# A change to a kernel

A Trainium2 kernel in raw Bass. Each change is traced through the code before it is run; then its result is given, and at the end why.

## The inputs

The reference program's inputs, by name, type and shape:

~~~text
x: float32 [8, 512, 512]
ctx_768: float32 [8, 512, 384]
L0_xattn_Wv: float32 [256, 512]
L0_xattn_bv: float32 [256]
L0_xattn_Wt: float32 [256, 384]
L0_xattn_bt: float32 [256]
L0_ffn_w1: float32 [2048, 512]
L0_ffn_conv_w: float32 [2048, 1, 3]
L0_ffn_conv_b: float32 [2048]
L0_ffn_w2: float32 [512, 2048]
L1_xattn_w_q: float32 [512, 512]
L1_xattn_b_q: float32 [512]
L1_xattn_w_k: float32 [384, 512]
L1_xattn_b_k: float32 [512]
L1_xattn_w_v: float32 [384, 512]
L1_xattn_b_v: float32 [512]
L1_xattn_w_o: float32 [512, 512]
L1_xattn_b_o: float32 [512]
L1_ffn_W_r: float32 [512, 512]
L1_ffn_W_k: float32 [512, 512]
L1_ffn_W_v: float32 [512, 512]
L1_ffn_mu_r: float32 [512]
L1_ffn_mu_k: float32 [512]
~~~

## The kernel

This version passes the check below. Parts that the changes do not touch are left out, as marked.

~~~python
from contextlib import ExitStack
import numpy as np
import concourse.bass as bass
from concourse import mybir
F32 = mybir.dt.float32
F16 = mybir.dt.float16
BF16 = mybir.dt.bfloat16
ALU = mybir.AluOpType
ACT = mybir.ActivationFunctionType
AX = mybir.AxisListType
P = 128
B, S, D = 8, 512, 512
DC, H0, F = 384, 256, 2048
NH, DH = 16, 32
TT = S // P
KD, KC, KH, KF = D // P, DC // P, H0 // P, F // P
NG = 4
EPS_LN = 1e-5
EPS_DEN = 1e-8
ROUND = 1.5 * 2.0 ** 23
# ... lines 21 to 23 left out
class Tally:
    def __init__(self, sem, per, by=1, base=0):
        self.sem, self.per, self.by, self.base = sem, per, by, base
    def count(self, b, k):
        return b * (self.per * self.by) + k * self.by + 1 + self.base
    def wait(self, eng, b, k):
        n = self.count(b, k)
        if isinstance(n, int) and n <= 1 + self.base:
            return
# ... lines 33 to 43 stand in the diff
        "cl p qkf qkh qkl vp V mx red mT mrow sc ex pv sum dn av rc an ab ah al o res bo part xf xh xl", 1) | each(
        "shq0 shk0 shq1 shk1 shq2 shk2 shq3 shk3 md0 md1 md2 md3", 1)
    m = each("hi lo raw", 0) | norm(1) | each("zf", 1 + TT) | each("zth ztl", TT) | each("zT0 zT1 zT2 zT3", 2 * 16) | each("part xf xh xl", 1 + KD) | each(
        "kp kf kk kh kl rp r vp y x out", 1)
    return dict(a=a, f=f, s=s, m=m)
AGAIN = (("s", "m0", "mv"), ("m", "zth", "w"), ("m", "ztl", "y"), ("m", "zT0", "add"), ("m", "zT1", "dot"),
         ("m", "zT2", "st"), ("m", "zT3", "z"))
def program(nc, x_d, ctx_d, wv_d, bv_d, wt_d, bt_d, w1_d, cw_d, cb_d, w2_d,
            wq_d, bq_d, wk_d, bk_d, wvv_d, bvv_d, wo_d, bo_d, wr_d, wkk_d, wvo_d, mur_d, muk_d, out_d):
    with ExitStack() as ctx:
        X = ctx.enter_context(nc.sbuf_tensor("X", [P, B * TT * D], F32))
        ident = ctx.enter_context(nc.sbuf_tensor("ident", [P, P], F32))
        ones = ctx.enter_context(nc.sbuf_tensor("ones", [P, P], F32))
        mhalf = ctx.enter_context(nc.sbuf_tensor("mhalf", [P, TT], F32))
        pairs = [ctx.enter_context(nc.psum_tensor(f"bank{i}", [P, 2, 512], F32)) for i in range(4)]
        banks = [pairs[i // 2][:, i % 2, :] for i in range(8)]
        def tile(b, q):
            return X[:, bass.ds(b * (TT * D) + q * D, D)]
        again = {(stage, name) for stage, name, _ in AGAIN}
        sems = {stage: {n: ctx.enter_context(nc.semaphore(f"{stage}_{n}")) for n in names if (stage, n) not in again}
                for stage, names in starts().items()}
        for stage, name, first in AGAIN:
            sems[stage][name] = sems["a"][first]
        env = dict(nc=nc, X=X, ident=ident, ones=ones, mhalf=mhalf, banks=banks, pairs=pairs, tile=tile, sems=sems)
# ... lines 68 to 74 stand in the diff
                   cf=cx[:, 0:2 * KC * S].bitcast(F32).rearrange("p (c s) -> p c s", s=S),
                   ch=rows_of(cx, 2 * KC, 3 * KC), cl=rows_of(cx, 3 * KC, 4 * KC),
                   z=env["wkv"][:, 0:2 * TT * D].bitcast(F32).rearrange("p (q d) -> p q d", d=D))
        with ExitStack() as ffn:
            raw = [ffn.enter_context(nc.sbuf_tensor(n, [P, k], F32))
                   for n, k in (("w1raw", KD * F + 4 * KH * S), ("w2raw", KD * F))]
            fm = lambda n, shape, dt=F32: ffn.enter_context(nc.sbuf_tensor("f_" + n, shape, dt))
            env.update(w1q=raw[0][:, 0:KD * F // 2].bitcast(F16), cb=fm("cb", [P, KF]), cwm=fm("cwm", [P, 3 * KF]),
                       am=fm("am", [P, TT]), s1=fm("s1", [P, TT]), rs1=fm("rs1", [P, TT]),
                       wm=fm("wm", [P, 2]), wr=fm("wr", [P, 2]), nround=fm("nround", [P, 1]), round_c=fm("round", [P, 1]))
            f_sem = lambda n: sems["f"][n]
            f_tally = lambda n, per: Tally(f_sem(n), per)
            env.update(f=dict(st=fm("st", [P, TT, 6]), mv=fm("mv", [P, TT, 2]), ve=fm("ve", [P, TT]),
                              rstd=fm("rstd", [P, TT]), z=env["z"]),
                       f_am=f_tally("am", 3), f_r1=f_tally("r1", TT), f_r2=f_tally("r2", TT))
# ... lines 90 to 97 stand in the diff
        if value:
            e.sem_inc(env["sems"][stage][n], value)
def norm_tools(env, a, sem, tally, load=None, parts=False):
    nc, X, tile = env["nc"], env["X"], env["tile"]
    st, mv, ve, rstd, z = a["st"], a["mv"], a["ve"], a["rstd"], a["z"]
    s_st, s_mv, s_ve, s_rstd, s_z, s_T = (tally(n, per) for n, per in
                                          (("st", TT), ("mv", TT), ("ve", 1), ("rstd", 1), ("z", TT), ("T", KD)))
    def stats(e, b, q):
        if load is not None and q == 0:
            load.wait(e, b, 1)
        e.bn_stats(st[:, q, :], tile(b, q)).then_inc(s_st.sem, 1)
    def moments(e, b):
        for q in range(TT):
            s_st.wait(e, b, q + 1)
            e.bn_aggr(mv[:, q, :], st[:, q, :]).then_inc(s_mv.sem, 1)
    def normalise(e, b, tiles=range(TT)):
        if 0 in tiles:
            s_rstd.wait(e, b, 1)
            s_T.wait(e, b, 0)
        for q in tiles:
            e.tensor_scalar(z[:, q, :], tile(b, q), mv[:, q, 0:1], rstd[:, q:q + 1],
                            ALU.subtract, ALU.mult).then_inc(s_z.sem, 1)
# ... lines 120 to 124 left out
    def pool(e, b):
        s_mv.wait(e, b, TT)
        s_z.wait(e, b, 0)
        e.tensor_scalar(ve[:, :], mv[:, :, 1], EPS_LN, None, ALU.add).then_inc(s_ve.sem, 1)
        s_ve.wait(e, b, 1)
        e.tensor_tensor(rstd[:, :], ve[:, :], env["mhalf"][:, :], ALU.pow).then_inc(s_rstd.sem, 1)
    def chunk(e, b, c, bank, src=None):
# ... lines 132 to 142 left out
def load_split(items, s_raw, s_hi, s_lo):
    def sync(e, which=range(len(items))):
        for n in which:
            src, stage, hi, lo = items[n]
            e.dma_start(stage.rearrange("p (c n) -> p c n", n=src.shape[2]), src).then_inc(s_raw[n], 16)
    def scalar(e, which=range(len(items))):
        for n in which:
            src, stage, hi, lo = items[n]
            e.wait_ge(s_raw[n], 16)
            e.activation(hi, stage, ACT.Copy, scale=WS).then_inc(s_hi, 1)
    def vector(e, which=range(len(items))):
        for n in which:
            src, stage, hi, lo = items[n]
            e.wait_ge(s_hi, n + 1)
            e.scalar_tensor_tensor(lo, stage, WS, hi, ALU.mult, ALU.subtract).then_inc(s_lo, 1)
# ... lines 158 to 161 left out
def cosine_attention(env, x_d, ctx_d, wv_d, bv_d, wt_d, bt_d, raw, w1_d, w2_d, cw_d, cb_d):
    nc, X, tile, banks, ident, ones = (env[k] for k in ("nc", "X", "tile", "banks", "ident", "ones"))
    with ExitStack() as ctx:
        sb = lambda n, shape, dt=F32: ctx.enter_context(nc.sbuf_tensor("a_" + n, shape, dt))
        sem = lambda n: env["sems"]["a"][n]
        a = dict(st=sb("st", [P, TT, 6]), mv=sb("mv", [P, TT, 2]), ve=sb("ve", [P, TT]), rstd=sb("rstd", [P, TT]),
                 z=env["z"])
        zh, zl, cf, ch, cl = (env[k] for k in ("zh", "zl", "cf", "ch", "cl"))
        wvh, wvl = sb("wvh", [P, KD * H0], F16), sb("wvl", [P, KD * H0], F16)
        wth, wtl = sb("wth", [P, KC * H0], F16), sb("wtl", [P, KC * H0], F16)
        bias = sb("bias", [P, 2 * KH])
        stage = raw[0][:, KD * F:]
        pf, sq = (stage[:, k * 2 * KH * S:(k + 1) * 2 * KH * S].rearrange("p (m s) -> p m s", s=S) for k in range(2))
        ph, pl = (env["rows_of"](env["wq"], k * 2 * KH, (k + 1) * 2 * KH) for k in range(2))
        nt, nmr = sb("nt", [P, S]), sb("nmr", [P, TT])
# ... lines 177 to 179 left out
        cw = sb("cw", [P, 3 * KF])
        am, s1, rs1, s_am, s_r1, s_r2 = (env[k] for k in ("am", "s1", "rs1", "f_am", "f_r1", "f_r2"))
        cb, cwm, wm, wr, w1q, nround, round_c = (env[k] for k in ("cb", "cwm", "wm", "wr", "w1q", "nround", "round_c"))
        PARTS = (4, 8)
        wsum, totals = sb("wsum", [P, sum(PARTS)]), sb("total", [P, 2])
        SUMS = {1: ((0, 0), (0, 1)), 2: ((0, 2), (0, 3)), 4: ((1, 0),), 5: ((1, 1), (1, 2)), 6: ((1, 3), (1, 4)),
                B - 1: ((1, 5), (1, 6), (1, 7))}
        QUANT, STATS_AT = {3: 0, 4: 1, 5: 2, 6: 3}, 3
# ... lines 188 to 193 stand in the diff
        s_ch, s_cl = tally("ch", 1), tally("cl", 1)
        s_proj, s_pf, s_sq = tally("proj", 2 * KH), tally("pf", 2 * KH), tally("sq", 2 * KH)
        s_ph, s_pl = tally("ph", 2 * KH), tally("pl", 2 * KH)
        s_norm, s_root, s_rec = tally("norm", 2), tally("root", 2), tally("rec", 2)
        s_nmr = tally("nmr", 2)
        s_wp, s_wm, s_wt = (sem(n) for n in ("wp", "wm", "wt"))
        s_dot, s_w, s_y, s_add = tally("dot", TT), tally("w", TT), tally("y", TT), tally("add", TT)
        order = [*range(KH, 2 * KH), *range(KH)]
        stats, moments, normalise, ln_p, chunk, ln_t, s_T, s_z, s_rstd = norm_tools(env, a, sem, tally, s_x, parts=True)
        f_stats, f_moments, f_normalise, f_ln_p, f_chunk, _, f_T, f_z, f_rstd = \
            env["f_norm"]
        ws, wa, wvec = load_split([
            (wt_d.rearrange("(c p) n -> p c n", p=P), stage[:, KD * H0:(KD + KC) * H0], wth[:, :], wtl[:, :]),
            (wv_d.rearrange("(c p) n -> p c n", p=P), stage[:, 0:KD * H0], wvh[:, :], wvl[:, :])],
            s_raw, s_hi, s_lo)
        def steps(e, step):
            for b in range(B):
                step(b, b == B - 1)
# ... lines 212 to 219 stand in the diff
            e.dma_start(bias[:, 0:KH], bv_d).then_inc(s_bias, 16)
            e.dma_start(bias[:, KH:2 * KH], bt_d).then_inc(s_bias, 16)
# ... lines 222 to 224 left out
            def body(b):
                s_x.wait(e, b, 0)
                e.dma_start(X[:, bass.ds(b * (TT * D), TT * D)].rearrange("p (q d) -> p q d", d=D),
                            x_d[bass.ds(b * S, S), :].rearrange("(q p) d -> p q d", p=P)).then_inc(s_x.sem, 16)
                s_cl.wait(e, b, 0)
                e.dma_start(cf[:, :, :], ctx_d[bass.ds(b * DC, DC), :].rearrange("(c p) s -> p c s", p=P))\
# ... lines 231 to 233 left out
        def _(e):
            e.memset(ident[:, :], 0.0).then_inc(s_const, 1)
            e.memset(ones[:, :], 1.0).then_inc(s_const, 1)
            e.memset(env["mhalf"][:, :], -0.5).then_inc(s_const, 1)
            e.wait_ge(s_const, 3)
            e.affine_select(out=ident[:, :], in_=ident[:, :], compare_op=ALU.not_equal, fill=1.0,
                            base=0, pattern=[[-1, P]], channel_multiplier=1).then_inc(s_const, 1)
            e.memset(nround[:, :], -ROUND).then_inc(s_const, 1)
            e.memset(round_c[:, :], ROUND).then_inc(s_const, 1)
            def context(b):
                s_ch.wait(e, b, 1)
                e.tensor_tensor(cl[:, :, :], cf[:, :, :], ch[:, :, :], ALU.subtract).then_inc(s_cl.sem, 1)
            def split(b, i):
                m = order[i]
                if i == 0:
# ... lines 249 to 256 stand in the diff
                s_rstd.wait(e, b, 1)
                e.tensor_tensor(nmr[:, :], mv[:, :, 0], rstd[:, :], ALU.mult).then_inc(s_nmr.sem, 1)
# ... lines 259 to 265 stand in the diff
                split(b, 1)
                if not last:
                    ln_p(e, b + 1)
                    centre(b + 1)
                split(b, 2)
                split(b, 3)
                if not last:
# ... lines 273 to 279 stand in the diff
            def high(b, c):
                s_proj.wait(e, b, 0)
                s_T.wait(e, b, c + 1)
                e.activation(zh[:, c, :], T[c][:, :], ACT.Copy).then_inc(s_zh.sem, 1)
            def project(b, i):
# ... lines 285 to 290 left out
                e.activation(pf[:, m, :], bank[:, :], ACT.Identity, bias=bias[:, m:m + 1], scale=1 / WS)\
# ... lines 292 to 296 left out
                e.activation(ph[:, m, :], pf[:, m, :], ACT.Copy).then_inc(s_ph.sem, 1)
# ... lines 298 to 300 left out
            def normalised(b, q):
                s_nmr.wait(e, b, 2)
                s_T.wait(e, b, 0)
                e.activation(z[:, q, :], tile(b, q), ACT.Identity, bias=nmr[:, q:q + 1], scale=rstd[:, q:q + 1])\
                    .then_inc(s_z.sem, 1)
            def context(b):
                s_cf.wait(e, b, 1)
                s_proj.wait(e, b, KH - 2 * KH)
                e.activation(ch[:, :, :], cf[:, :, :], ACT.Copy).then_inc(s_ch.sem, 1)
# ... lines 310 to 313 left out
            def root_v(b):
                s_norm.wait(e, b, 2)
# ... lines 316 to 326 stand in the diff
                e.activation(z[:, q, :], z[:, q, :], ACT.Copy, scale=s1[:, q:q + 1], bias=ROUND)\
                    .then_inc(s_r1.sem, 1)
# ... lines 329 to 335 stand in the diff
                e.activation(zh[:, c, :], T[c][:, :], ACT.Copy).then_inc(s_zh.sem, 1)
            e.wait_ge(s_const, 6)
            for n, (r, src) in enumerate(zip(raw, (w1_d, w2_d))):
                e.dma_start(r[:, 0:KD * F].rearrange("p (c n) -> p c n", n=src.shape[1]),
                            src.rearrange("(c p) n -> p c n", p=P)).then_inc(s_raw[n], 16)
            def step(b, last):
# ... lines 342 to 344 left out
                if not last:
                    context(b + 1)
                    normalised(b + 1, 0)
                    normalised(b + 1, 1)
# ... lines 349 to 364 left out
        def _(e):
            def low(b, c):
                s_zh.wait(e, b, c + 1)
                e.tensor_tensor(zl[:, c, :], T[c][:, :], zh[:, c, :], ALU.subtract).then_inc(s_zl.sem, 1)
# ... lines 369 to 387 left out
            def quantised(i):
                piece = raw[0][:, i * F:(i + 1) * F]
                e.wait_ge(s_ws, PARTS[0])
                e.tensor_scalar(piece, piece, wr[:, 0:1], 1.0, ALU.mult, ALU.min).then_inc(s_wt, 1)
                e.wait_ge(s_wt, 2 * i + 1)
                e.tensor_scalar(piece, piece, -1.0, ROUND, ALU.max, ALU.add).then_inc(s_wt, 1)
            def token_scales():
                f_z.wait(e, 0, TT)
                e.tensor_reduce(am[:, :], z[:, :, :], AX.X, ALU.max, apply_absolute_value=True).then_inc(s_am.sem, 1)
# ... lines 397 to 404 left out
            def low_f(c):
                s_zh.wait(e, B, c + 1)
                e.tensor_tensor(zl[:, c, :], T[c][:, :], zh[:, c, :], ALU.subtract).then_inc(s_zl.sem, 1)
# ... lines 408 to 417 left out
            def weight(b, q):
                s_y.wait(e, b, q - 1)
                e.tensor_scalar(w[:, q % 2, :], NT[:, :], rv[:, q:q + 1], 1.0 / EPS_DEN, ALU.mult, ALU.min)\
                    .then_inc(s_w.sem, 1)
            def weigh(b, q):
                s_w.wait(e, b, q + 1)
                s_dot.wait(e, b, q + 1)
                s_add.wait(e, b, max(q - 1, 0))
                e.tensor_tensor(y[:, q % 2, :], DB[q][:, :], w[:, q % 2, :], ALU.mult).then_inc(s_y.sem, 1)
            def tokens(b):
# ... lines 428 to 437 stand in the diff
                else:
                    s_T.wait(e, b, KD)
# ... lines 440 to 451 left out
                reciprocals(b)
                weight(b, 0)
# ... lines 454 to 468 stand in the diff
                        f_stats(e, 0, q)
                    f_moments(e, 0)
# ... lines 471 to 474 left out
        def _(e):
            e.wait_ge(s_const, 4)
            def project(b, i):
# ... lines 478 to 481 left out
                if i == KH:
                    s_zl.wait(e, b, KD)
                    if b == 0:
                        e.wait_ge(s_lo, 2)
                if i < 2:
                    s_y.wait(e, b, i - 1)
# ... lines 488 to 490 left out
                for c in range(k):
                    cols = slice(c * H0 + (m % KH) * P, c * H0 + (m % KH + 1) * P)
# ... lines 493 to 529 left out
            def total(i):
                e.wait_ge(s_ws, sum(PARTS) + 2 if i else PARTS[0] + 1)
                s_root.wait(e, B - 1 if i else 2, 2)
                e.matmul(NV[:, 8 + i:9 + i], ones[:, :], totals[:, i:i + 1], start=True, stop=True).then_inc(s_wp, 1)
            def transposed(b, c, prev=None):
# ... lines 535 to 539 left out
                if prev is not None and c < 2:
                    s_zl.wait(e, prev, c + 1)
                if prev is not None and c >= 2:
                    s_y.wait(e, prev, c - 1)
# ... lines 544 to 547 left out
            def step(b, last):
# ... lines 549 to 560 left out
                    dots_low(b, q)
                if last:
                    total(1)
# ... lines 564 to 570 stand in the diff
        sb = lambda n, shape, dt=F32: ctx.enter_context(nc.sbuf_tensor("f_" + n, shape, dt))
        sem = lambda n: env["sems"]["f"][n]
        tally = lambda n, per, by=1: Tally(sem(n), per, by)
        z, mv, rstd = (env["f"][k] for k in ("z", "mv", "rstd"))
        am, s1, rs1, s_am, s_r1, s_r2 = (env[k] for k in ("am", "s1", "rs1", "f_am", "f_r1", "f_r2"))
        w1q, cb, cwm, wm, wr, nround, round_c = (env[k] for k in ("w1q", "cb", "cwm", "wm", "wr", "nround", "round_c"))
        w2q = sb("w2q", [P, KF * D], F16)
        w1raw, w2raw = raw
        NG, NQ = 8, 8
        pairs = w1raw[:, KD * F // 2:].rearrange("p (j s i) -> p j s i", s=S, i=2)
# ... lines 581 to 583 left out
        zz, wq, wkv, cf, ch = (env[k] for k in ("zz", "wq", "wkv", "cf", "ch"))
        zh = lambda odd, c: (zz, wq)[odd][:, c * S:(c + 1) * S]
        zl = lambda odd, c: (zz, wq)[odd][:, (KD + c) * S:(KD + c + 1) * S]
        raw_q = w1q[:, 0:2 * KD * D].bitcast(F32)
        raw_k = w1q[:, 2 * KD * D:2 * (KD + KC) * D].bitcast(F32)
        next_h = (wq[:, 0:KD * D], wkv[:, 0:KC * D])
        next_l = (wq[:, KD * D:2 * KD * D], wkv[:, KC * D:2 * KC * D])
        nmr = sb("nmr", [P, TT])
# ... lines 592 to 608 left out
        HB, AB, OB = banks[0:3], banks[3], banks[4:8]
        NHB = len(HB)
        s_wd, s_ws, s_wt, s_wq, s_c = (sem(n) for n in ("wd", "ws", "wt", "wq", "c"))
        s_zh, s_zl = tally("zh", KD), tally("zl", KD)
        s_h, s_y, s_c1, s_g = (tally(n, KF) for n in ("h", "y", "c1", "g"))
# ... lines 614 to 620 left out
        s_tm = sem("tm")
        stats, moments, normalise, ln_p, chunk, ln_t, s_T, s_z, s_rstd = env["f_norm"]
# ... lines 623 to 639 left out
        def slot(e, b, r):
            if r < NQ:
                s_l2.wait(e, b - 1, r + NQ + 1 if r + NQ + 1 < KF else s_l2.per)
# ... lines 643 to 651 left out
            step(B - 1, 1, True, True, False, False, True)
        block = ctx.enter_context(nc.Block())
        @block.sync
# ... lines 655 to 660 stand in the diff
            e.wait_ge(s_wd, 32)
            s_g.wait(e, B - 1, KF)
            s_pk.wait(e, B - 1, s_pk.per)
            e.dma_start(cf, ctx_d[0:DC, :].rearrange("(c p) s -> p c s", p=P)).then_inc(s_wd, 16)
        @block.gpsimd
        def _(e):
# ... lines 667 to 673 left out
            def tap(b, odd, j):
                s_t.wait(e, b, nsplit(j + 1))
                s_c1.wait(e, b, j + 1)
                o = y[j % NY][:, 0:S - 1]
                e.tensor_tensor(o, o, t[:, (nsplit(j) + odd) % NTP, 0:S - 1], ALU.add).then_inc(s_c3.sem, 1)
            def centre(b):
                s_rstd.wait(e, b, 1)
                e.tensor_tensor(nmr[:, :], mv[:, :, 0], rstd[:, :], ALU.mult).then_inc(s_nmr.sem, 1)
                s_nmr.wait(e, b, 1)
                e.tensor_scalar(nmr[:, :], nmr[:, :], -1.0, None, ALU.mult).then_inc(s_nmr.sem, 1)
            def step(b, odd, has_a, has_c, ahead, ahead2, extra=False):
                for j in range(KF):
                    if has_c:
                        for r in in_step(lambda r: SCALED[r] - KF, j):
                            scaled(b - 2, odd, r)
                    if has_a:
                        for r in in_step(lambda r: SCALED[r], j):
                            scaled(b - 1, 1 - odd, r)
                    if ahead2 and j == 9:
                        ln_p(e, b + 2)
                        centre(b + 2)
                    if j not in DIRECT:
                        tap(b, odd, j)
            ln_p(e, 1)
            centre(1)
# ... lines 699 to 704 stand in the diff
                s_h.wait(e, b - 1, 0)
                s_T.wait(e, b, c + 1)
                e.activation(zh(odd, c), bank[:, :], ACT.Copy).then_inc(s_zh.sem, 1)
            def middle(b, odd, j):
                s_g.wait(e, b, j - NY + 1)
                s_h.wait(e, b, j + 1)
                e.activation(y[j % NY], hb(odd, j), ACT.Identity, bias=cb[:, j:j + 1],
                             scale=cwm[:, 3 * j + 1:3 * j + 2]).then_inc(s_y.sem, 1)
            def late(b, odd, j):
                p = nsplit(j)
                s_c3.wait(e, b, p + 1 - NTP if odd or p >= NTP else min(p - 1, 0))
                e.activation(t[:, (p + odd) % NTP, 0:S - 1], hb(odd, j)[:, 1:S], ACT.Copy,
                             scale=cwm[:, 3 * j + 2:3 * j + 3]).then_inc(s_t.sem, 1)
            def silu(b, odd, j, reused):
                if j in DIRECT:
                    s_c1.wait(e, b, j + 1)
# ... lines 721 to 728 left out
            def whole(b, odd, r):
                slot(e, b, r)
                s_u.wait(e, b, r + 1)
                e.activation(gq[:, r % NQ, :], g(odd, ORDER[r]), ACT.Copy, bias=RAISE).then_inc(s_ga.sem, 1)
# ... lines 733 to 736 left out
            def normalised(b, q):
                s_nmr.wait(e, b, 2)
                s_T.wait(e, b, 0)
                e.activation(z[:, q, :], tile(b, q), ACT.Identity, bias=nmr[:, q:q + 1], scale=rstd[:, q:q + 1])\
                    .then_inc(s_z.sem, 1)
# ... lines 742 to 804 left out
        def _(e):
            def ratio(i):
                piece = w2raw[:, i * F:(i + 1) * F]
                e.tensor_scalar(piece, piece, wr[:, 1:2], 1.0, ALU.mult, ALU.min).then_inc(s_wt, 1)
            def ternary(i):
                piece = w2raw[:, i * F:(i + 1) * F]
# ... lines 811 to 841 left out
            def largest(b, odd, k):
# ... lines 843 to 849 left out
                src = others if odd and k == 0 else pairs
# ... lines 851 to 935 left out
        def _(e):
            def linear1(b, odd, j):
                if j == 0:
                    s_zl.wait(e, b, KD)
                s_c1.wait(e, b, j + 1 - NHB if odd or j >= NHB else min(j - 1, 0))
                for c in range(KD):
                    cols = slice(c * F + j * P, c * F + (j + 1) * P)
                    e.matmul(hb(odd, j), w1q[:, cols], zh(odd, c), start=(c == 0), stop=False)
                    last = e.matmul(hb(odd, j), w1q[:, cols], zl(odd, c), start=False, stop=(c == KD - 1))
                last.then_inc(s_h.sem, 1)
            def maxima(b):
                s_pk.wait(e, b, s_pk.per)
# ... lines 948 to 965 left out
            def linear2(b, r, split=False):
                if r == 0:
                    s_res.wait(e, b, 0)
                    if split:
                        s_zl.wait(e, b + 2, KD)
# ... lines 971 to 973 left out
            def transposed(b, c, has_c, extra):
# ... lines 975 to 977 left out
                elif has_c:
                    s_res.wait(e, b - 3, c)
# ... lines 980 to 986 stand in the diff
                    if has_a:
                        for r in in_step(lambda r: SECOND[r], j):
                            linear2(b - 1, r, ahead or extra)
                    if not has_a and j == 15:
                        e.wait_ge(s_wq, 1)
                        s_zl.wait(e, b + 1, 1)
                        for i in range(KF):
                            last = e.matmul(AB[:, :], ident16[:, :], w2q[:, i * D:(i + 1) * D],
                                            start=(i == 0), stop=(i == KF - 1))
                        last.then_inc(s_ws, 1)
                    if has_a and j == 4:
                        if not has_c:
                            e.wait_ge(s_wq, 2)
                        maxima(b - 1)
                    if has_a and j == 7:
# ... lines 1002 to 1009 left out
            for r in range(13, KF):
                linear2(B - 2, r)
            spread(B - 1)
            s_res.wait(e, B - 1, 0)
            unshift()
# ... lines 1015 to 1021 stand in the diff
    Q_AT = ((-1, -1, 1, 3), (-1, -1, 1, 3), (0, 1, 2, 3), (0, 1, 2, 3))
    K_AT = ((3, 5, 7), (5, 7, 7), (7, 7.5, 11), (3, 3.5, 5))
# ... lines 1024 to 1035 left out
    with ExitStack() as ctx:
        sb = lambda n, shape, dt=F32: ctx.enter_context(nc.sbuf_tensor("s_" + n, shape, dt))
        sem = lambda n: env["sems"]["s"][n]
        tally = lambda n, per, by=1: Tally(sem(n), per, by)
        z = sb("z", [P, TT, D])
        a = dict(st=sb("st", [P, TT, 6]), mv=sb("mv", [P, TT, 2]), ve=sb("ve", [P, TT]), rstd=sb("rstd", [P, TT]),
                 z=z)
        zz, cx, wq, wkv, mu, omu = (env[k] for k in ("zz", "cx", "wq", "wkv", "mu", "omu"))
        rows_of, zh, zl, cf, ch, cl = (env[k] for k in ("rows_of", "zh", "zl", "cf", "ch", "cl"))
        qkh = (rows_of(cx, 4 * KC, 4 * KC + 2), sb("qkh", [P, 2, S], F16))
        qkl = rows_of(cx, 4 * KC + 2, 4 * KC + 4)
# ... lines 1047 to 1053 stand in the diff
        mx, mrow = sb("mx", [P, 4, TT]), sb("mrow", [4 * TT, P], F16)
        E = sb("E", [P, 12, S])
        AT = sb("AT", [P, 2, S])
# ... lines 1057 to 1065 left out
        MX, MAXED, NUM, DEN, R6, R7 = banks[0:4], pairs[0:2], banks[4], banks[5], banks[6], banks[7]
# ... lines 1067 to 1069 left out
        s_hi, s_lo, s_b, s_c = (sem(n) for n in ("hi", "lo", "b", "c"))
        s_raw = [sem(f"raw{i}") for i in range(4)]
        s_cf = tally("cf", 1, 16)
        s_zh, s_zl, s_ch, s_cl = tally("zh", KD), tally("zl", KD), tally("ch", KC), tally("cl", 1)
        s_p, s_qkf, s_qkh, s_qkl = (tally(n, 2 * NG) for n in ("p", "qkf", "qkh", "qkl"))
        s_vp, s_V = tally("vp", NG), tally("V", NG)
        s_sh = [[tally(f"sh{n}{m}", NSH, 16) for n in "qk"] for m in range(NG)]
        s_mx, s_red = tally("mx", TT * NG), tally("red", 2 * TT * NG)
        s_m0 = Tally(sem("m0"), TT, 1, B * TT)
# ... lines 1079 to 1085 stand in the diff
        s_part, s_xf, s_xh, s_xl = (tally(n, 2 * KD) for n in ("part", "xf", "xh", "xl"))
        norm_env = dict(env, tile=lambda b, q: tile(0 if isinstance(b, int) and b == B else b, q))
        stats, moments, normalise, ln_p, chunk, ln_t, s_T, s_z, s_rstd = norm_tools(norm_env, a, sem, tally, parts=True)
        es = E[:, :, :].rearrange("p u s -> p (u s)")
        ws, wa, wvec = load_split([(d.rearrange("(c p) n -> p c n", p=P), st[:, o:o + k * D], wh[n][:, :], wl[n][:, :])
                                   for n, k, d, st, o in (("v", KC, wv_d, es, 0), ("o", KD, wo_d, es, SLOT[2] * S))],
# ... lines 1092 to 1110 left out
        def stack(e, b, m, w, which=range(12)):
# ... lines 1112 to 1115 left out
            dst = (QA, KA)[w]
# ... lines 1117 to 1124 left out
        def _(e):
            def context(b):
                s_cl.wait(e, b, 0)
                e.dma_start(cf[:, :, :], (ctx_d[bass.ds(b * DC, DC), :]).rearrange("(c p) s -> p c s", p=P))\
                    .then_inc(s_cf.sem, 16)
# ... lines 1130 to 1134 left out
            def step(b, m, first, last):
                proj, nxt, div, late = what(b, m, first, last)
                if m == 0 and not last:
                    context(b + 1)
# ... lines 1139 to 1142 left out
                if proj:
                    stack(e, *proj, 0)
                if last and m == 2:
                    e.wait_ge(s_sc.sem, s_sc.count(b, 16 * 2))
# ... lines 1147 to 1154 stand in the diff
            for dst, src in ((bv, bv_d), (bo, bo_d)):
                e.dma_start(dst[:, :], src).then_inc(s_raw[3], 16)
            ws(e, (1,))
            stack(e, 0, 1, 0)
            stack(e, 0, 1, 1)
            e.dma_start(mu[:, 0:KD], muk_d).then_inc(s_raw[2], 16)
            e.dma_start(mu[:, KD:2 * KD], mur_d).then_inc(s_raw[2], 16)
            steps(step, e)
            for k in range(2):
                e.wait_ge(s_sc.sem, s_sc.count(B - 1, 16 * (NG - 1 + k)))
                e.dma_start(raw_r[:, k * HALF:(k + 1) * HALF].rearrange("p (c n) -> p c n", n=D),
                            wr_d[k * KD // 2 * P:(k + 1) * KD // 2 * P, :].rearrange("(c p) n -> p c n", p=P))\
                    .then_inc(s_raw[(3, 0)[k]], 16)
        @block.gpsimd
        def _(e):
            def context(b):
                s_ch.wait(e, b, KC)
                e.tensor_tensor(cl[:, :, :], cf[:, :, :], ch[:, :, :], ALU.subtract).then_inc(s_cl.sem, 1)
            def low(b, m, w, f=qkf[:, :]):
                s_sh[(m - 1) % NG][w].wait(e, b, NSH if m else 0)
                s_qkh.wait(e, b, 2 * m + w + 1)
                e.tensor_tensor(qkl[:, w, :], f, qkh[m % 2][:, w, :], ALU.subtract).then_inc(s_qkl.sem, 1)
            def summed(b, m, p, i):
# ... lines 1178 to 1180 left out
                e.tensor_tensor(into, into, other, ALU.add).then_inc(s_sum.sem, 1)
            def divided(b, m):
                s_o.wait(e, b, 0)
                s_ah.wait(e, b, m + 1)
                e.tensor_tensor(atl[:, m, :], AT[:, m % 2, :], ath[:, m, :], ALU.subtract).then_inc(s_al.sem, 1)
            def mixed(i):
# ... lines 1187 to 1190 left out
                e.tensor_tensor(xl[:, i, :], xf[i % 3], xh[:, i, :], ALU.subtract).then_inc(s_xl.sem, 1)
            def step(b, m, first, last):
                proj, nxt, div, late = what(b, m, first, last)
# ... lines 1194 to 1212 left out
                if last and m == 1:
# ... lines 1214 to 1216 left out
                    e.tensor_scalar(omu[:, :], mu[:, :], -1.0, 1.0, ALU.mult, ALU.add).then_inc(s_c, 1)
# ... lines 1218 to 1224 left out
                    mixed(0)
                    mixed(1)
# ... lines 1227 to 1233 stand in the diff
            e.memset(KA[MROW:MROW + 1, 0, :, :], MS).then_inc(s_c, 1)
            e.wait_ge(s_c, 1)
# ... lines 1236 to 1244 left out
            for q in range(TT):
                e.wait_ge(s_ah.sem, s_ah.count(B - 1, NG) + q)
                cols = slice(q * P, (q + 1) * P)
# ... lines 1248 to 1250 left out
        def _(e):
            def high(b, c, bank):
                s_p.wait(e, b, -1)
                s_T.wait(e, b, c + 1)
                e.activation(zh[:, c, :], bank[:, :], ACT.Copy).then_inc(s_zh.sem, 1)
            def context(b, c):
                s_cf.wait(e, b, 1)
                s_vp.wait(e, b, 0)
                e.activation(ch[:, c, :], cf[:, c, :], ACT.Copy).then_inc(s_ch.sem, 1)
            def queries(b, m, w, bank=None, f=None):
                if f is None:
                    s_qkl.wait(e, b, 2 * m + w)
                    f = qkf[:, :]
                s_p.wait(e, b, 2 * m + w + 1)
                e.activation(f, (bank or (R7 if w else banks[q_bank(m)]))[:, :], ACT.Identity, bias=(bq, bk)[w][:, m:m + 1],
                             scale=1 / WS).then_inc(s_qkf.sem, 1)
                s_sh[(m - 2) % NG][w].wait(e, b, NSH if m >= 2 else 0)
                s_mx.wait(e, b, TT * (m - 1))
                s_qkf.wait(e, b, 2 * m + w + 1)
                e.activation(qkh[m % 2][:, w, :], f, ACT.Copy).then_inc(s_qkh.sem, 1)
# ... lines 1271 to 1321 left out
            def step(b, m, first, last):
                proj, nxt, div, late = what(b, m, first, last)
# ... lines 1324 to 1346 left out
                for u in range(UNITS):
# ... lines 1348 to 1364 left out
                    if proj and u == 3:
                        queries(*proj, 0)
                    if late and u == 7 and m == 1:
                        divided(*late)
                    if proj and u == (11 if m == 2 else 7):
                        queries(*proj, 1)
# ... lines 1371 to 1374 left out
                    if late and u == 11 and (m == 0 or m == 3 and not last):
                        divided(*late)
# ... lines 1377 to 1383 stand in the diff
            queries(0, 1, 0, R6)
            queries(0, 1, 1)
# ... lines 1386 to 1389 left out
            for q in range(TT):
                cols = slice(q * P, (q + 1) * P)
                e.wait_ge(s_an.sem, s_an.count(B - 1, NG) + q)
                e.activation(AT[:, 1, cols], AT[:, 1, cols], ACT.Identity, bias=bv[:, NG - 1:NG]).then_inc(s_ab.sem, 1)
                e.wait_ge(s_ab.sem, s_ab.count(B - 1, NG) + q)
                e.activation(ath[:, NG - 1, cols], AT[:, 1, cols], ACT.Copy).then_inc(s_ah.sem, 1)
# ... lines 1396 to 1398 left out
            e.activation(mixed_h[1][0][:, HALF:], raw_r[:, HALF:], ACT.Copy, scale=WS).then_inc(s_hi, 1)
        @block.vector
        def _(e):
            def low(b, c, bank):
                s_zh.wait(e, b, c + 1)
                e.tensor_tensor(zl[:, c, :], bank[:, :], zh[:, c, :], ALU.subtract)\
                    .then_inc(s_zl.sem, 1)
            def maxima(b, m, q):
                s_mT.wait(e, b, m)
                s_mx.wait(e, b, TT * m + q + 1)
                for i in range(2):
                    e.tensor_reduce(mx[:, 2 * i:2 * i + 2, q], MAXED[i][:, :, :], AX.X, ALU.max).then_inc(s_red.sem, 1)
            def reciprocals(b, m, i, n):
                s_dn.wait(e, b, 8 * (m + 1))
                e.reciprocal(DEN[:, i * n:(i + 1) * n], DEN[:, i * n:(i + 1) * n]).then_inc(s_rc.sem, 1)
            def divide(b, m):
                s_av.wait(e, b, m + 1)
# ... lines 1416 to 1429 left out
            def step(b, m, first, last):
                proj, nxt, div, late = what(b, m, first, last)
# ... lines 1432 to 1479 left out
            for i in range(TT):
                cols = slice(i * P, (i + 1) * P)
# ... lines 1482 to 1490 left out
        def _(e):
# ... lines 1492 to 1499 left out
            def queries(b, m, w, c, bank=None):
                bank = bank or (7 if w else q_bank(m))
                n, k, xh, xl = (("q", KD, zh, zl), ("k", KC, ch, cl))[w]
                if c == 0:
                    if m == 0:
                        (s_zl, s_cl)[w].wait(e, b, (KD, 1)[w])
                    if bank in reader:
                        take(bank)
                    reader[bank] = (s_qkf, b, 2 * m + w + 1)
                cols = lambda x: lambda c: x[n][:, c * D + m * P:c * D + (m + 1) * P]
                last = product(banks[bank][:, :], cols(wh), cols(wl), lambda c: xh[:, c, :], lambda c: xl[:, c, :], c, k)
                if c == k - 1:
                    last.then_inc(s_p.sem, 1)
            def values(b, m, t, i=None):
                begin = i is not None
# ... lines 1515 to 1519 left out
                cols = lambda x: lambda c: x["v"][:, c * D + m * P:c * D + (m + 1) * P]
# ... lines 1521 to 1570 left out
            def output(b, q, c, i=6, end=False):
# ... lines 1572 to 1583 left out
                cols = lambda x: lambda c: x["o"][:, c * D:(c + 1) * D]
# ... lines 1585 to 1587 left out
            def step(b, m, first, last):
                proj, nxt, div, late = what(b, m, first, last)
# ... lines 1590 to 1635 left out
            def begin(m, w):
                for c in range((KD, KC)[w]):
                    queries(0, m, w, c, 6 + w)
            def first_maxima(q, i):
                s_red.wait(e, 0, max(2 * q + i - 1, 0))
                for h in range(2 * i, 2 * i + 2):
# ... lines 1642 to 1648 stand in the diff
            first_maxima(0, 0)
            first_maxima(0, 1)
            begin(1, 1)
# ... lines 1652 to 1667 left out
            for h in range(4):
                e.matmul(DEN[h * DH:(h + 1) * DH, :], ones[:, 0:DH], E[:, SLOT[3] + h, :], start=False, stop=True)\
                    .then_inc(s_dn.sem, 1)
# ... lines 1671 to 1673 left out
def channel_mix(env, wvo_d, out_d):
    nc, X, tile, banks, ident = (env[k] for k in ("nc", "X", "tile", "banks", "ident"))
    with ExitStack() as ctx:
        sb = lambda n, shape, dt=F32: ctx.enter_context(nc.sbuf_tensor("m_" + n, shape, dt))
        sem = lambda n: env["sems"]["m"][n]
        tally = lambda n, per, by=1: Tally(sem(n), per, by)
        a = dict(st=sb("st", [P, TT, 6]), mv=sb("mv", [P, TT, 2]), ve=sb("ve", [P, TT]), rstd=sb("rstd", [P, TT]),
                 z=sb("z", [P, TT, D]))
        zz, cx, wq, wkv, mu, omu = (env[k] for k in ("zz", "cx", "wq", "wkv", "mu", "omu"))
# ... lines 1683 to 1696 left out
        s_raw = [sem("raw")]
# ... lines 1698 to 1702 left out
        s_rp, s_r, s_vp, s_y, s_x = (tally(n, TT) for n in ("rp", "r", "vp", "y", "x"))
        s_out = tally("out", 1, 16)
        stats, moments, _, ln_p, _, _, _, s_z, s_rstd = norm_tools(env, a, sem, tally, parts=True)
        ws, wa, wvec = load_split([(wvo_d.rearrange("(c p) n -> p c n", p=P), stage[:, :], wh[2], wl[2])], s_raw, s_hi, s_lo)
        block = ctx.enter_context(nc.Block())
        @block.sync
        def _(e):
# ... lines 1710 to 1716 left out
            def transposed(b):
                for q in range(TT):
                    cols = slice(q * P, (q + 1) * P)
# ... lines 1720 to 1732 left out
        def _(e):
# ... lines 1734 to 1742 left out
            def joined(b, q):
# ... lines 1744 to 1746 left out
                cols = slice(q * P, (q + 1) * P)
# ... lines 1748 to 1823 left out
        def _(e):
# ... lines 1825 to 1830 left out
            def normalise(b, q):
                s_rstd.wait(e, b, 1)
                e.tensor_scalar(z[:, q, :], tile(b, q), mv[:, q, 0:1], rstd[:, q:q + 1],
                                ALU.subtract, ALU.mult).then_inc(s_z.sem, 1)
# ... lines 1835 to 1843 left out
            def add(b, q):
                s_y.wait(e, b, q + 1)
                e.tensor_tensor(tile(b, q), tile(b, q), y[:, q % 2, :], ALU.add).then_inc(s_x.sem, 1)
# ... lines 1847 to 1876 left out
        def _(e):
# ... lines 1878 to 1883 left out
            def keys(b):
                for m in range(KD):
# ... lines 1886 to 1888 left out
                    cols = lambda w: lambda c: w[:, c * D + m * P:c * D + (m + 1) * P]
# ... lines 1890 to 1950 left out
~~~

## The check

Each version is built for the chip and then run in the instruction-level simulator with its race detector on. The run must end, and the outputs must be finite and agree with the reference within bounds. A version can fail by a data race, a semaphore race, a deadlock, NaN or inf, wrong values, a read of memory that it has not written, or a refusal by the build. The simulator fills memory that was never written with NaN and refuses most reads of bytes that still belong to an earlier tile.

## Change 1, to the kernel above

~~~diff
--- before.py
+++ after.py
@@ -33,11 +33,12 @@
         eng.wait_ge(self.sem, n)
         if not isinstance(n, int) and eng.engine in (mybir.EngineType.Pool, mybir.EngineType.DVE, mybir.EngineType.SP):
             eng.nop(nofuse=True)
+BEGUN = 2
 def starts():
     each = lambda names, value: {n: value for n in names.split()}
     norm = lambda batch: each("st mv z", 1 + batch * TT) | each("ve rstd", 1 + batch) | each("T", 1 + batch * KD)
     a = each("hi lo bias const ws wp wm wt raw0 raw1", 0) | norm(0) | each(
-        "x cf zh zl ch cl proj pf sq ph pl norm root rec nmr dot w y add", 1)
+        "zh zl ch cl proj pf sq ph pl norm root rec dot w y add", 1) | each("nmr", 3) | each("cf x", 1)
     f = each("wd ws wt wq c tm", 0) | norm(0) | each("am r1 r2", 1) | each(
         "h y c1 g t c3 pk c2 aT am2 rs2 bc s2b u gq ga l2 res", 1) | each("nmr", 3) | each("zh zl", 1 + KD)
     s = each("hi lo b c raw0 raw1 raw2 raw3 m0", 0) | norm(1) | each("zh zl", 1 + KD) | each("ch", 1 + KC) | each("cf", 17) | each(
@@ -68,7 +69,8 @@
         sm = lambda n, shape, dt=F32: ctx.enter_context(nc.sbuf_tensor("sm_" + n, shape, dt))
         env.update(zz=sm("zz", [P, 2 * KD * (S + 1)], F16), cx=sm("cx", [P, 4 * KD * S], F16),
                    wq=sm("wq", [P, 2 * KD * D], F16), wkv=sm("wkv", [P, 4 * KC * D], F16),
-                   mu=sm("mu", [P, 2 * KD]), omu=sm("omu", [P, 2 * KD]))
+                   mu=sm("mu", [P, 2 * KD]), omu=sm("omu", [P, 2 * KD]),
+                   bq=sm("bq", [P, D // P]), bk=sm("bk", [P, D // P]))
         rows_of = lambda x, lo, hi: x[:, lo * S:hi * S].rearrange("p (c s) -> p c s", s=S)
         zz, cx = env["zz"], env["cx"]
         env.update(rows_of=rows_of, zh=rows_of(zz, 0, KD), zl=rows_of(zz, KD, 2 * KD),
@@ -90,8 +92,8 @@
             f_tile = lambda b, q: tile(0 if isinstance(b, int) and b == B else b, q)
             env.update(f_norm=norm_tools(dict(env, tile=f_tile), env["f"], f_sem, f_tally, parts=True))
             cosine_attention(env, x_d, ctx_d, wv_d, bv_d, wt_d, bt_d, raw, w1_d, w2_d, cw_d, cb_d)
-            ternary_ffn(env, raw, w2_d, ctx_d, wq_d, wk_d)
-        softmax_attention(env, ctx_d, bq_d, bk_d, wvv_d, bvv_d, wo_d, bo_d, wr_d, wkk_d, mur_d, muk_d)
+            ternary_ffn(env, raw, w2_d, ctx_d, wq_d, wk_d, bq_d, bk_d)
+        softmax_attention(env, ctx_d, wvv_d, bvv_d, wo_d, bo_d, wr_d, wkk_d, mur_d, muk_d)
         channel_mix(env, wvo_d, out_d)
 def credit(e, env, stage):
     for n, value in starts()[stage].items():
@@ -188,6 +190,7 @@
         T, PB, NT, NV, DB = banks[0:2] + banks[6:8], banks[2:4], banks[4], banks[5], banks[6:8] + banks[2:4]
         tally = lambda n, per, by=1: Tally(sem(n), per, by)
         s_x, s_cf = tally("x", 1, 16), tally("cf", 1, 16)
+        s_first = [env["sems"]["s"][n] for n in ("sum", "dn", "av")] + [s_x.sem]
         s_hi, s_lo, s_bias, s_const, s_ws = (sem(n) for n in ("hi", "lo", "bias", "const", "ws"))
         s_raw, LOADED = [sem(f"raw{i}") for i in range(2)], 32
         s_zh, s_zl = tally("zh", KD), tally("zl", KD)
@@ -212,8 +215,8 @@
         block = ctx.enter_context(nc.Block())
         @block.sync
         def _(e):
-            e.dma_start(X[:, 0:TT * D].rearrange("p (q d) -> p q d", d=D),
-                        x_d[0:S, :].rearrange("(q p) d -> p q d", p=P)).then_inc(s_x.sem, 16)
+            for q in range(TT):
+                e.dma_start(X[:, q * D:(q + 1) * D], x_d[q * P:(q + 1) * P, :]).then_inc(s_first[q], 16)
             e.dma_start(cf[:, :, :], ctx_d[0:DC, :].rearrange("(c p) s -> p c s", p=P)).then_inc(s_cf.sem, 16)
             ws(e)
             credit(e, env, "a")
@@ -249,8 +252,8 @@
                     s_dot.wait(e, b, 0)
                 s_ph.wait(e, b, i + 1)
                 e.tensor_tensor(pl[:, m, :], pf[:, m, :], ph[:, m, :], ALU.subtract).then_inc(s_pl.sem, 1)
-            def add(b):
-                for q in range(TT):
+            def add(b, last):
+                for q in range(TT - 1 if last else TT):
                     s_y.wait(e, b, q + 1)
                     e.tensor_tensor(tile(b, q), tile(b, q), y[:, q % 2, :], ALU.add).then_inc(s_add.sem, 1)
             def centre(b):
@@ -259,7 +262,6 @@
                 s_nmr.wait(e, b, 1)
                 e.tensor_scalar(nmr[:, :], nmr[:, :], -1.0, None, ALU.mult).then_inc(s_nmr.sem, 1)
             ln_p(e, 0)
-            centre(0)
             context(0)
             def step(b, last):
                 split(b, 0)
@@ -273,7 +275,7 @@
                     context(b + 1)
                 if b == STATS_AT + 1:
                     f_ln_p(e, 0)
-                add(b)
+                add(b, last)
             steps(e, step)
         @block.scalar
         def _(e):
@@ -316,11 +318,9 @@
                 e.activation(nv[:, :], NV[:, 0:TT], ACT.Sqrt).then_inc(s_root.sem, 1)
             context(0)
             wa(e, (0,))
-            for q in range(TT):
-                normalised(0, q)
-            wa(e, (1,))
             for c in range(KD):
                 high(0, c)
+            wa(e, (1,))
             e.wait_ge(s_bias, 64)
             def rescaled(q):
                 s_am.wait(e, 0, 3)
@@ -329,7 +329,7 @@
             def settled(i):
                 e.wait_ge(s_wt, 2 * (i + 1))
                 piece = slice(i * F, (i + 1) * F)
-                e.activation(w1q[:, piece], raw[0][:, piece], ACT.Copy, bias=-ROUND)
+                e.activation(w1q[:, piece], raw[0][:, piece], ACT.Copy, bias=-ROUND).then_inc(s_const, 1)
             def high_f(c):
                 s_proj.wait(e, B, 0)
                 f_T.wait(e, 0, c + 1)
@@ -428,10 +428,18 @@
                 for q in range(TT):
                     stats(e, b, q)
                 moments(e, b)
-            tokens(0)
-            wvec(e)
+            for q in range(TT):
+                if q < TT - 1:
+                    e.wait_ge(s_first[q], 16)
+                else:
+                    s_x.wait(e, 0, 1)
+                e.bn_stats(a["st"][:, q, :], tile(0, q)).then_inc(sem("st"), 1)
+            moments(e, 0)
+            normalise(e, 0)
+            wvec(e, (0,))
             for c in range(KD):
                 low(0, c)
+            wvec(e, (1,))
             def step(b, last):
                 if not last:
                     tokens(b + 1)
@@ -454,15 +462,19 @@
                 weight(b, 1)
                 weigh(b, 0)
                 weigh(b, 1)
+                if last:
+                    for c in range(KD):
+                        low_f(c)
                 weight(b, 2)
                 weight(b, 3)
                 weigh(b, 2)
                 weigh(b, 3)
-                for c in range(KD):
-                    if not last:
+                if last:
+                    s_y.wait(e, b, TT)
+                    e.tensor_tensor(tile(b, TT - 1), tile(b, TT - 1), y[:, 1, :], ALU.add).then_inc(s_add.sem, 1)
+                else:
+                    for c in range(KD):
                         low(b + 1, c)
-                    else:
-                        low_f(c)
                 if b == STATS_AT:
                     s_add.wait(e, 0, TT)
                     for q in range(TT):
@@ -564,7 +576,15 @@
                 for c in range(KD):
                     transposed(b + 1, c, b)
             steps(e, step)
-def ternary_ffn(env, raw, w2_d, ctx_d, wq_d, wk_d):
+            s_zl.wait(e, B, KD)
+            e.wait_ge(s_const, 6 + KD)
+            for j in range(BEGUN):
+                for c in range(KD):
+                    cols = slice(c * F + j * P, c * F + (j + 1) * P)
+                    e.matmul(banks[j][:, :], w1q[:, cols], zh[:, c, :], start=(c == 0), stop=False)
+                    last = e.matmul(banks[j][:, :], w1q[:, cols], zl[:, c, :], start=False, stop=(c == KD - 1))
+                last.then_inc(env["sems"]["f"]["h"], 1)
+def ternary_ffn(env, raw, w2_d, ctx_d, wq_d, wk_d, bq_d, bk_d):
     nc, X, banks, ident, ones = (env[k] for k in ("nc", "X", "banks", "ident", "ones"))
     tile = lambda b, q: env["tile"](0 if isinstance(b, int) and b == B else b, q)
     with ExitStack() as ctx:
@@ -655,6 +675,8 @@
         def _(e):
             credit(e, env, "s")
             credit(e, env, "m")
+            for name, src in (("bq", bq_d), ("bk", bk_d)):
+                e.dma_start(env[name][:, :], src).then_inc(env["sems"]["s"]["b"], 16)
             s_h.wait(e, B - 1, KF)
             for r, d in ((raw_q, wq_d), (raw_k, wk_d)):
                 e.dma_start(r.rearrange("p (c n) -> p c n", n=D), d.rearrange("(c p) n -> p c n", p=P)).then_inc(s_wd, 16)
@@ -699,6 +721,8 @@
             steps(e, step)
             for r in (12, 13, 14, 15):
                 scaled(B - 2, 0, r)
+            e.wait_ge(s_wq, 5)
+            e.tensor_tensor(env["cl"][:, :, :], cf[:, :, :], ch[:, :, :], ALU.subtract).then_inc(env["sems"]["s"]["cl"], 1)
         @block.scalar
         def _(e):
             def high(b, odd, c, bank):
@@ -980,7 +1004,8 @@
                 chunk(e, b, c, zbank(c))
             def step(b, odd, has_a, has_c, ahead, ahead2, extra=False):
                 for j in range(KF):
-                    linear1(b, odd, j)
+                    if has_a or j >= BEGUN:
+                        linear1(b, odd, j)
                     if has_c:
                         for r in in_step(lambda r: SECOND[r] - KF, j):
                             linear2(b - 2, r)
@@ -1015,7 +1040,16 @@
             for r in range(KF):
                 e.wait_ge(s_ga.sem, s_ga.count(B - 1, r + 1))
                 products(r)
-def softmax_attention(env, ctx_d, bq_d, bk_d, wv_d, bv_d, wo_d, bo_d, wr_d, wkk_d, mur_d, muk_d):
+            s_zl.wait(e, B, KD)
+            s_c1.wait(e, B - 1, KF)
+            e.wait_ge(s_tm, KF + 1)
+            for c in range(KD):
+                cols = slice(c * D, c * D + P)
+                e.matmul(HB[0][:, :], next_h[0][:, cols], zh(0, c), start=(c == 0), stop=False)
+                e.matmul(HB[0][:, :], next_h[0][:, cols], zl(0, c), start=False, stop=False)
+                last = e.matmul(HB[0][:, :], next_l[0][:, cols], zh(0, c), start=False, stop=(c == KD - 1))
+            last.then_inc(env["sems"]["s"]["p"], 1)
+def softmax_attention(env, ctx_d, wv_d, bv_d, wo_d, bo_d, wr_d, wkk_d, mur_d, muk_d):
     nc, X, tile, banks, pairs, ident, ones = (env[k] for k in ("nc", "X", "tile", "banks", "pairs", "ident", "ones"))
     UNITS = 4 * TT
     NSH = 12
@@ -1047,7 +1081,7 @@
         part_w = lambda x, k, i: x[:, i * k * D:(i + 1) * k * D]
         wh = dict(q=part_w(wq, KD, 0), k=part_w(wkv, KC, 0), v=part_w(wkv, KC, 2), o=sb("woh", [P, KD * D], F16)[:, :])
         wl = dict(q=part_w(wq, KD, 1), k=part_w(wkv, KC, 1), v=part_w(wkv, KC, 3), o=sb("wol", [P, KD * D], F16)[:, :])
-        bq, bk, bv, bo = sb("bq", [P, NG]), sb("bk", [P, NG]), sb("bv", [P, NG]), sb("bo", [P, D])
+        bq, bk, bv, bo = env["bq"], env["bk"], sb("bv", [P, NG]), sb("bo", [P, D])
         qkf = sb("qkf", [P, S])
         QA, KA = sb("QA", [P, NG, 4, S], F16), sb("KA", [P, NG, 4, S], F16)
         V = sb("V", [P, NG, TT, 4 * DH])
@@ -1079,7 +1113,7 @@
         s_mT, s_mrow = tally("mT", NG), tally("mrow", NG)
         s_md = [tally(f"md{m}", 1, 16) for m in range(NG)]
         s_sc, s_ex, s_pv = tally("sc", 16 * NG), tally("ex", 16 * NG), tally("pv", 16 * NG)
-        s_sum, s_dn, s_av = tally("sum", 4 * NG), tally("dn", 8 * NG), tally("av", NG)
+        s_sum, s_dn, s_av = (Tally(sem(n), per, 1, 16) for n, per in (("sum", 4 * NG), ("dn", 8 * NG), ("av", NG)))
         s_rc, s_an = tally("rc", 2 * NG), tally("an", NG)
         s_ab, s_ah, s_al = (tally(n, NG) for n in ("ab", "ah", "al"))
         s_o, s_res, s_bo = tally("o", TT), tally("res", TT), tally("bo", TT)
@@ -1147,8 +1181,6 @@
                     e.wait_ge(s_raw[2], 32)
                     e.dma_start(raw_k.rearrange("p (c n) -> p c n", n=D), wkk_d.rearrange("(c p) n -> p c n", p=P))\
                         .then_inc(s_raw[2], 16)
-            for dst, src in ((bq, bq_d), (bk, bk_d)):
-                e.dma_start(dst[:, :], src).then_inc(s_b, 16)
             ws(e, (0,))
             stack(e, 0, 0, 0)
             stack(e, 0, 0, 1, range(7, 12))
@@ -1227,7 +1259,6 @@
                 e.tensor_tensor(tile(b, m), tile(b, m), bo[:, :], ALU.add).then_inc(s_bo.sem, 1)
                 if last and m == 3:
                     divided(b, 2)
-            context(0)
             low(0, 0, 0)
             low(0, 0, 1, AT[:, 0, :])
             s_qkl.wait(e, 0, 2)
@@ -1377,7 +1408,7 @@
                 if last and m == 3:
                     divided(b, 2)
             e.wait_ge(s_b, 32)
-            queries(0, 0, 0, R6)
+            queries(0, 0, 0, banks[0])
             wa(e, (0,))
             queries(0, 0, 1, R7, AT[:, 0, :])
             stack(e, 0, 0, 1, range(7))
@@ -1642,7 +1673,6 @@
                     head = slice(h * DH, (h + 1) * DH)
                     last = e.matmul(MX[h][:, :], qkh[0][head, 0, q * P:(q + 1) * P], qkh[0][head, 1, :], start=True, stop=True)
                 last.then_inc((s_m0, s_mx)[i].sem, 1)
-            begin(0, 0)
             begin(0, 1)
             begin(1, 0)
             s_qkh.wait(e, 0, 2)
~~~

### Trace

1. Hunks in order.
- `starts`: `BEGUN = 2`; stage a `nmr` credit 3; `cf x` credited last.
- `bq`, `bk` become `[P, 4]` tensors living for the whole program; signatures follow.
- `s_first`: stage s `sum`, `dn`, `av`, plus `s_x.sem`.
- Batch 0 of `X` is loaded by four DMAs.
- Pool: `add` skips q=3 on the last batch; `centre(0)` removed.
- Scalar: `normalised(0, q)` removed; `wa(e, (1,))` moved after `high`; `settled` increments `s_const`.
- Vector: per-tile `bn_stats`, `normalise(e, 0)`, `wvec` split; `low_f` earlier; add of tile (7,3).
- TensorE, end of stage a: linear1 j=0,1 into banks 0,1, incrementing f `h`.
- FFN: `bq`/`bk` DMAs on s `b`; Pool writes `cl`; first step skips j<2; query projection into `HB[0]`, incrementing s `p`.
- Softmax: tallies with base 16; bias DMAs, `context(0)` and `begin(0, 0)` removed; the first `queries` reads `banks[0]`.

2. Borrowed semaphores. Stage s is credited in the FFN block, so `sum`, `dn`, `av` are 0 in stage a. Each carries one DMA. The Trainium skill, "DMA: Bandwidth & Descriptors", states that only the full 16 means all data landed and asks for one semaphore per transfer in flight. `e.wait_ge(s_first[q], 16)` for q=0..2 meets both. For q=3, `s_x.wait(e, 0, 1)` is 17, which needs DMA and credit. The batch-1 load waits on `s_x.wait(e, 1, 0)`, also 17, so it cannot fill that count. After the credit the three hold 17, equal to `1 + base`; `count` carries the base for every caller.

3. Batch-0 normalisation. `st` goes 1→5 and `moments` waits for 2..5. `normalise` waits `s_rstd` (0,1)=2, raised by Pool after `s_mv.wait(e, 0, TT)`, which orders the reads of `mv`. `s_z` still gains 4, so `s_z.wait(e, 1, 0)`=5 is met. Can `moments(e, 1)` overwrite `mv` under `normalise`? `low(0, c)` stands between them and waits on `s_zh`, which follows `s_T`, the transposes of `z`. The wait on `s_z` ahead of `chunk` is left out and unchanged.

4. `nmr`. The removed `centre(0)` gave two increments, and credit 3 replaces 1+2. `centre(1)` raises 4, waits (1,1)=4, raises 5; `normalised(1, q)` waits (1,2)=5. `centre(7)` ends at 17=count(7,2). Batch 0 no longer reads `nmr`, so nothing unwritten is read.

5. Late split of `wv`. Its staging `stage[:, 0:1024]` aliases `pf[:, 0:2]`. Those rows are projected at i=2,3, behind `e.wait_ge(s_lo, 2)` at `i == KH`, so `wvec(e, (1,))` has finished reading. Rows 2,3 alias the `wt` staging, consumed by `wvec(e, (0,))`; TensorE's wait for i=0 is left out. Is there a cycle? `wa(1)` follows `high(0, 3)`, which needs only transposes; `wvec(1)` follows `low(0, 3)`; `project` i=2 waits for both. The chain runs one way.

6. `s_const`. Pool gives 6 increments. `settled` runs on Scalar behind its own `e.wait_ge(s_const, 6)`, so the waits for 3, 4 and 6 cannot be met by the new increments. `QUANT` has four pieces, giving 10 = `6 + KD`, which covers all four `w1q` column blocks.

7. Last step, b=7. `low_f(c)` waits `s_zh` (8,c+1), which needs the transposes into banks 0,1,6,7. Those wait `s_y.wait(e, prev, c - 1)`: 1 for c=2, 2 for c=3. `weigh(7,0)` and `weigh(7,1)` precede `low_f`, so both are met. Only `weight`/`weigh` 2 and 3 moved behind it, and no printed wait before the transposes needs them. Vector's add waits `s_y` (7,4), covering its own write of `y[:, 1, :]`. Pool's add q=2 and Vector's add q=3 raise `s_add` unordered. Could a wait be met by either? `weigh(7,3)` waits (7,2) before Vector's add exists; no printed wait asks for (7,3). The total stays 33, so the reuse as `zT0` keeps its start.

8. Early linear1. `s_zl.wait(e, B, KD)`=37=1+32+4, reached after `low_f(3)`. Banks 0 and 1 have by then been read by `high_f` and `low_f`. Vector's remaining reads are on banks 2, 3, 4 and 5. The Trainium skill, "PSUM — Partial Sum Buffer", places collisions within one bank only. Each group opens with `start=(c == 0)` in its own bank; operands are F16 from SBUF, `[128,128]` by `[128,512]`. `zh[:, c, :]` is the same range as `zh(0, c)`. f `h` gains 2, the FFN's first step (`has_a` false) skips j=0,1, and j=2 raises count(0,3)=4. The dropped `s_zl.wait(e, 0, KD)` was met by credit. `hb` is left out; `HB = banks[0:3]`.

9. Biases. Both DMAs raise s `b` from 0 and `e.wait_ge(s_b, 32)` needs both in full. `D // P` = `NG` = 4, the old shape. Stages a and f gain 32 bytes per partition. The printed FFN tensors already add to about 210,500 bytes against roughly 212,992. The remaining allocations are left out, so the total cannot be formed.

10. `cl` in the FFN. Pool reads `cf` and `ch` and writes `cx` elements 4608..6143 after `e.wait_ge(s_wq, 5)`. All operands are in SBUF, legal for GpSimd. Credits `ch` 1+KC and `cf` 17 show that batch 0's `ch` is produced in the FFN. The increments of `s_wq` and any FFN alias of `cx` are in lines left out. s `cl` becomes 2=count(0,1), which `begin(0, 1)` and `context(1)` wait for. The removed `s_ch.wait(e, 0, KC)` was met by credit.

11. Early query projection. `s_zl` (8,4)=37 is a value `linear2` already waits for at b+2=8. `s_c1.wait(e, B - 1, KF)` is the bank-release wait that `linear1` uses. The increments of `s_tm` up to 17 are left out. Columns `c*D..c*D+P` equal m=0 of `queries`, and `next_h[0]`, `next_l[0]` equal `wh["q"]`, `wl["q"]`. s `p` becomes 2=count(0,1); `begin(0, 1)` gives 3 and `begin(1, 0)` gives 4, the order Scalar expects.

12. Bank 0 in softmax. Scalar reads it in `queries(0, 0, 0, banks[0])`; `first_maxima` then writes `MX[0]`, the same bank. `s_qkh.wait(e, 0, 2)` precedes that write, and the `qkh` copies follow `s_qkf.wait`, so the read is complete. Bank 6 has no earlier reader now, so losing `reader[6]` drops no needed wait. Of the waits removed with `begin(0, 0)`, `s_zl` (0,4)=5 equals its credit.

13. Weighing. Every printed count agrees and no printed line yields a fault. The riskiest printed access is the write of `MX[0]` over the carried query bank, closed by `s_qkh.wait(e, 0, 2)`. The remaining risks sit in unprinted lines: first a race on the early `cl` write, closed only by `e.wait_ge(s_wq, 5)`; then a count of 5 or 17 never reached; then space. The version is expected to pass.

Verdict before the run: it passes the check (chance of passing: 60 in 100).

### Result

The version passed the check. It also gave the right result on a Trainium2 chip.

## Why change 1 passed

A near version failed with a semaphore race:

~~~text
SemaphoreRace: Activation (I-395) increments semaphore 118:a_zh from 2 to 3 and is not ordered after DVE (I-869)'s wait for it >= 2, which can be met by SP (I-67) (incremented it to 1) and also by this update: on hardware the wait may pass after either.
~~~

From that version to this one:

~~~diff
--- before.py
+++ after.py
@@ -39,5 +39,5 @@
     norm = lambda batch: each("st mv z", 1 + batch * TT) | each("ve rstd", 1 + batch) | each("T", 1 + batch * KD)
     a = each("hi lo bias const ws wp wm wt raw0 raw1", 0) | norm(0) | each(
-        "x cf zh zl ch cl proj pf sq ph pl norm root rec dot w y add", 1) | each("nmr", 3)
+        "zh zl ch cl proj pf sq ph pl norm root rec dot w y add", 1) | each("nmr", 3) | each("cf x", 1)
     f = each("wd ws wt wq c tm", 0) | norm(0) | each("am r1 r2", 1) | each(
         "h y c1 g t c3 pk c2 aT am2 rs2 bc s2b u gq ga l2 res", 1) | each("nmr", 3) | each("zh zl", 1 + KD)
~~~

The weak place was the order of the credits. `credit` issues one `sem_inc` per name with a nonzero start on SP, in the order of `starts()`, while the other engines already run. The deciding rule, which the message shows at work: an increment that a wait did not count, but that can also meet it in place of a counted one, must be ordered after that wait or after the increments that the wait counted.

The wait for `a_zh` >= 2 is likely `low(0, 0)`, since count(0,1) = 2. The step from 2 to 3 is likely `high(0, 1)`. If the credit can land late, two `high` increments reach 2 without it.

Before the change, Scalar's `normalised(0, q)` likely closed this: `s_nmr.wait(e, b, 2)` = 3 needed the `nmr` credit, which followed the `zh` credit. The change removes that call. In the near version the printed waits ahead of `high` (`cf`, `T`, and behind it `st`, `mv`, `ve`, `rstd`, `x`) rest on credits issued before that of `zh`.

`| each("cf x", 1)` restores the order. Scalar's `context(0)` waits `s_cf` for 17, the DMA's 16 plus the credit, so every `high` follows the `zh` credit. Vector's `s_x.wait(e, 0, 1)` = 17 follows all stage a credits.

The message does not show that the near version would read stale data on a chip; no such run is shown.

The trace in hindsight. The forecast was right without the deciding reason. Step 1 noted "`cf x` credited last" and step 2 that 17 "needs DMA and credit", but no step joined them. Step 4 recounted `nmr` (3 + 14 = 17) and missed that the removed `s_nmr.wait` also ordered Scalar after the `zh` credit. Step 13 named `MX[0]` as riskiest; the fault shown lies in the credit order.

Steps 3, 5, 8, 9, 10 and 11 rested on left-out lines (`chunk`, TensorE's wait for i=0, `hb`, allocations, `s_wq`, `s_tm`). The pass settles that the space suffices, that counts 5 and 17 are reached, and that the detector found no race on `cl`.

To carry over. Where one engine presets semaphores with a run of `sem_inc` while the others already work, removing or moving an early wait calls for checking that each increment a wait does not count still comes after that wait, or after the credit and the other increments that the wait counts. Find the wait that needs a credit issued later in that run.
